# A change to a kernel

A Trainium2 kernel in raw Bass. Each change is traced through the code before it is run; then its result is given, and at the end why.

## The inputs

From the reference program:

~~~python
kernel_name = 'mk_flamingo_gated_d1_seqx_r4_5f0d0f'
~~~

The reference program's inputs, by name, type and shape:

~~~text
x: float32 [32, 112, 256]
ctx_1024: float32 [32, 375, 256]
fside_Bx16_0: float32 [32, 16]
g_xattn: float32 [1]
g_ffn: float32 [1]
L0_xattn_ln1_w: float32 [256]
L0_xattn_ln1_b: float32 [256]
L0_xattn_ln2_w: float32 [256]
L0_xattn_ln2_b: float32 [256]
L0_xattn_Wq: float32 [256, 1024]
L0_xattn_Wkv: float32 [256, 2048]
L0_xattn_Wout: float32 [1024, 256]
L0_ffn_w1: float32 [1024, 256]
L0_ffn_b1: float32 [1024]
L0_ffn_w2: float32 [256, 1024]
L0_ffn_b2: float32 [256]
~~~

## The kernel

This version passes the check below.

~~~python
import concourse.bass as bass
from concourse import mybir
F32 = mybir.dt.float32
F16 = mybir.dt.float16
ALU = mybir.AluOpType
ACT = mybir.ActivationFunctionType
X = mybir.AxisListType.X
B, SQ, D = 32, 112, 256
SK, H, DH = 375, 16, 64
INNER = H * DH
FF = 1024
P = 128
KC = D // P
IC = INNER // P
TT, TP = 3, SK // 3
KEYS = [(0, P), (P, P), (2 * P, SK - 2 * P)]
PADK = 3 * P
HALF = 512
QPAD = 128
VW = DH + 1
EPS = 1e-5
W_SCALE = 64.0
ROUND = 1.5 * 2 ** 23
QMAX = 127.0
PAIRS = H // 2
SLOTS = PAIRS
LAG = 3
PBUF = 4
JOBS = [
    (0, "V01", 0), (0, "V02", 0), (0, "O0", -1),
    (1, "K0", 1), (1, "Q1", 0), (1, "K1", 1),
    (2, "XT", -2), (2, "V10", 0), (2, "K2", 1), (2, "ZX", 1),
    (3, "F0", -2), (3, "V11", 0), (3, "K3", 1), (3, "O1", -1),
    (4, "F1", -2), (4, "K4", 1), (4, "V12", 0), (4, "HT", -3),
    (5, "WO", -1), (5, "F2", -3),
    (6, "Q0", 1), (6, "K5", 1), (6, "Z0", 2),
    (7, "Z1", 2), (7, "K6", 1), (7, "K7", 1), (7, "V00", 1),
]
WORK_BANKS = 3
assert len(JOBS) % WORK_BANKS == 0
INDEX = {name: n for n, (_, name, _) in enumerate(JOBS)}
FIRST, LAST = -2, B + 2
def bank_of(name):
    return INDEX[name] % WORK_BANKS
def alive(batch):
    return 0 <= batch < B
def is_first(it, n):
    return it == n
def uses_until(it, name):
    j = INDEX[name]
    n = sum(alive(t + off) for t in range(FIRST, it) for m, (_, _, off) in enumerate(JOBS)
            if m % WORK_BANKS == j % WORK_BANKS)
    return n + sum(alive(it + JOBS[m][2]) for m in range(j % WORK_BANKS, j + 1, WORK_BANKS))
def iterations(body, between=None):
    for it in range(FIRST, LAST + 1):
        body(it, it % 2)
        if between and it < 4:
            between(it)
def build(nc, x, ctx, fside, g_x, g_f, ln1w, ln1b, ln2w, ln2b, wq, wkv, wout, w1, b1, w2, b2, out):
    from contextlib import ExitStack
    with ExitStack() as st:
        def sb(name, shape, dt=F32):
            return st.enter_context(nc.sbuf_tensor(name, shape, dt))
        def sem(name):
            return st.enter_context(nc.semaphore(name))
        stage = sb("stage", [P, 12 * INNER])
        wkv_f = stage[:, 0:4 * INNER].rearrange("p (k n) -> p k n", k=KC)
        wq_f = stage[:, 4 * INNER:6 * INNER].rearrange("p (k n) -> p k n", k=KC)
        wout_f = stage[:, 6 * INNER:8 * INNER].rearrange("p (k n) -> p k n", k=IC)
        w1_f = stage[:, 8 * INNER:10 * INNER].rearrange("p (k n) -> p k n", k=KC)
        w2_f = stage[:, 10 * INNER:12 * INNER].rearrange("p (k n) -> p k n", k=FF // P)
        x1_b2 = stage[0:SQ, 0:B * D]
        wkv_h, wkv_l = sb("wkv_h", [P, KC, 2 * INNER], F16), sb("wkv_l", [P, KC, 2 * INNER], F16)
        wq_h, wq_l = sb("wq_h", [P, KC, INNER], F16), sb("wq_l", [P, KC, INNER], F16)
        wout_h, wout_l = sb("wout_h", [P, IC, D], F16), sb("wout_l", [P, IC, D], F16)
        w1_t, w2_t = sb("w1_t", [P, KC, FF], F16), sb("w2_t", [P, FF // P, D], F16)
        ident, ident_h = sb("ident", [P, P]), sb("ident_h", [P, P], F16)
        ones, minus_half, round_col = sb("ones", [P, P]), sb("minus_half", [P, 4]), sb("round_col", [P, 1])
        lnw1, lnb1, lnw2, lnb2 = (sb(n, [P, KC]) for n in ("lnw1", "lnb1", "lnw2", "lnb2"))
        side, side_mul, side_add = (sb(n, [P, B, IC]) for n in ("side", "side_mul", "side_add"))
        gates, tanh_x, tanh_f = sb("gates", [P, 2]), sb("tanh_x", [P, 1]), sb("tanh_f", [P, 1])
        tanh_xs = sb("tanh_xs", [P, 1])
        b1_row, b2_row = sb("b1_row", [SQ, FF]), sb("b2_row", [SQ, D])
        w_abs, w_mean, w_inv = sb("w_abs", [P, 2]), sb("w_mean", [P, 2]), sb("w_inv", [P, 2])
        ctx_in, ctx_n = sb("ctx_in", [TP, TT, D]), sb("ctx_n", [TP, TT, D])
        x_in, x_n = sb("x_in", [SQ, D]), sb("x_n", [SQ, D])
        ctx_bn, ctx_mv, ctx_ve, ctx_rs = sb("ctx_bn", [TP, TT, 6]), sb("ctx_mv", [TP, TT, 2]), sb("ctx_ve", [TP, TT]), sb("ctx_rs", [TP, TT])
        ctx_nm, ctx_nb = sb("ctx_nm", [TP, TT]), sb("ctx_nb", [TP, TT])
        x_bn, x_mv, x_ve, x_rs = sb("x_bn", [SQ, 6]), sb("x_mv", [SQ, 2]), sb("x_ve", [SQ, 1]), sb("x_rs", [SQ, 1])
        x_nm, x_nb = sb("x_nm", [SQ, 1]), sb("x_nb", [SQ, 1])
        zf, zxf = sb("zf", [P, KC, SK]), sb("zxf", [P, KC, SQ])
        z = [sb(f"z{i}", [P, 2, KC, SK], F16) for i in range(2)]
        zx = sb("zx", [P, 2, KC, SQ], F16)
        k_h, k_l = sb("k_h", [P, IC, SK], F16), sb("k_l", [P, IC, SK], F16)
        v_h, v_l = sb("v_h", [P, TT, H, VW], F16), sb("v_l", [P, TT, H, VW], F16)
        q_f = sb("q_f", [P, IC, SQ])
        q_h, q_l = sb("q_h", [P, IC, SQ], F16), sb("q_l", [P, IC, SQ], F16)
        neg_max, row_inv = sb("neg_max", [SQ, 2]), sb("row_inv", [SQ, H])
        prob = sb("prob", [SQ, 2, 2, SK])
        pn = [sb(f"pn{i}", [SQ, 2, 2, PADK], F16) for i in range(PBUF)]
        pt = [sb(f"pt{i}", [P, 2, 2, TT, QPAD], F16) for i in range(PBUF)]
        attn = sb("attn", [SQ, INNER])
        ot_h, ot_l = sb("ot_h", [P, IC, SQ], F16), sb("ot_l", [P, IC, SQ], F16)
        x_res, x1 = sb("x_res", [SQ, D]), sb("x1", [SQ, D])
        x1_bn, x1_mv, x1_ve, x1_c = sb("x1_bn", [SQ, 6]), sb("x1_mv", [SQ, 2]), sb("x1_ve", [SQ, 1]), sb("x1_c", [SQ, 1])
        xc, xr, xq = sb("xc", [SQ, D]), sb("xr", [SQ, D]), sb("xq", [SQ, D], F16)
        amax1, clip1, inv1, qs1, deq1 = (sb(n, [SQ, 1]) for n in ("amax1", "clip1", "inv1", "qs1", "deq1"))
        xqt = sb("xqt", [P, KC, SQ], F16)
        hid, hid_g, hid_r = sb("hid", [SQ, FF]), sb("hid_g", [SQ, FF]), sb("hid_r", [SQ, FF])
        hid_q = sb("hid_q", [SQ, FF], F16)
        ssq, inv_ff, eps_col, g_ms, g_ve, g_rs = (sb(n, [SQ, 1]) for n in ("ssq", "inv_ff", "eps_col", "g_ms", "g_ve", "g_rs"))
        amax2, clip2, inv2, qs2, deq2, deq2t = (sb(n, [SQ, 1]) for n in ("amax2", "clip2", "inv2", "qs2", "deq2", "deq2t"))
        hqt = sb("hqt", [P, FF // P, SQ], F16)
        y = sb("y", [SQ, D])
        ps_s = st.enter_context(nc.psum_tensor("ps_s", [P, 2, HALF], F32))
        ps_o = st.enter_context(nc.psum_tensor("ps_o", [P, 2, HALF], F32))
        work = st.enter_context(nc.psum_tensor("work", [P, WORK_BANKS, HALF], F32))
        wk_in, wv_in, wq_in, wout_in, w1_in, w2_in, ln_in, small_in = (sem(n) for n in ("wk_in", "wv_in", "wq_in", "wout_in", "w1_in", "w2_in", "ln_in", "small_in"))
        ctx_loaded, x_loaded, res_loaded, y_stored = (sem(n) for n in ("ctx_loaded", "x_loaded", "res_loaded", "y_stored"))
        consts_ready, gates_ready, side_ready, abs_ready, abs_summed, mean_ready = (sem(n) for n in (
            "consts_ready", "gates_ready", "side_ready", "abs_ready", "abs_summed", "mean_ready"))
        hi_split, lo_split, tern_rounded, tern_ready = (sem(n) for n in ("hi_split", "lo_split", "tern_rounded", "tern_ready"))
        full = [sem(f"full{b}") for b in range(WORK_BANKS)]
        evacuated = [sem(f"evacuated{b}") for b in range(WORK_BANKS)]
        hi_done = sem("hi_done")
        ctx_stats, ctx_normed, z_ready = (sem(n) for n in ("ctx_stats", "ctx_normed", "z_ready"))
        zx_ready, quant2_ready, scaled2 = sem("zx_ready"), sem("quant2_ready"), sem("scaled2")
        x1_stats, x1_rms, x1_b2_ready, xq_ready, gelu_done, hid_sq, scaled, quant_ready, g_rms, hq_ready = (sem(n) for n in (
            "x1_stats", "x1_rms", "x1_b2_ready", "xq_ready", "gelu_done", "hid_sq", "scaled", "quant_ready", "g_rms", "hq_ready"))
        scored, max_ready, exp_done, p_hi, p_lo, pv_done = (sem(n) for n in (
            "scored", "max_ready", "exp_done", "p_hi", "p_lo", "pv_done"))
        turned = [sem(f"turned{i}") for i in range(PBUF)]
        o_normed, q_ready = sem("o_normed"), sem("q_ready")
        HI_JOBS = [n for _, n, _ in JOBS if n[0] in "VK" or n in ("O0", "O1")]
        def hi_until(it, name):
            off = {n: o for _, n, o in JOBS}
            n = sum(alive(t + off[m]) for t in range(FIRST, it) for m in HI_JOBS)
            return n + sum(alive(it + off[m]) for m in HI_JOBS[:HI_JOBS.index(name) + 1])
        block = st.enter_context(nc.Block())
        @block.sync
        def _(sp):
            def load_ctx(b):
                sp.dma_start(ctx_in[:], ctx[b].rearrange("(t p) d -> p t d", p=TP)).then_inc(ctx_loaded, 16)
            def load_x(b):
                sp.dma_start(x_in[:], x[b]).then_inc(x_loaded, 16)
            load_ctx(0)
            load_x(0)
            for dst, src in ((lnw1, ln1w), (lnb1, ln1b), (lnw2, ln2w), (lnb2, ln2b)):
                sp.dma_start(dst[:], src).then_inc(ln_in, 16)
            wkv_v = wkv.rearrange("(k p) n -> p k n", p=P)
            sp.dma_start(wkv_f[:, :, 0:INNER], wkv_v[:, :, 0:INNER]).then_inc(wk_in, 16)
            sp.dma_start(gates[:, 0:1], g_x.partition_broadcast(P)).then_inc(small_in, 16)
            sp.dma_start(gates[:, 1:2], g_f.partition_broadcast(P)).then_inc(small_in, 16)
            for r in range(2):
                sp.dma_start(side[DH * r:DH * (r + 1)].rearrange("p b c -> p (b c)"),
                             fside[r:r + 1, :].partition_broadcast(DH)).then_inc(small_in, 16)
            sp.dma_start(b1_row[:], b1.partition_broadcast(SQ)).then_inc(small_in, 16)
            sp.dma_start(b2_row[:], b2.partition_broadcast(SQ)).then_inc(small_in, 16)
            sp.dma_start(wq_f, wq.rearrange("(k p) n -> p k n", p=P)).then_inc(wq_in, 16)
            sp.dma_start(wkv_f[:, :, INNER:2 * INNER], wkv_v[:, :, INNER:2 * INNER]).then_inc(wv_in, 16)
            def setup(it):
                if it == -2:
                    sp.dma_start(wout_f, wout.rearrange("(k p) n -> p k n", p=P)).then_inc(wout_in, 16)
                    sp.dma_start(w1_f, w1.rearrange("(k p) n -> p k n", p=P)).then_inc(w1_in, 16)
                    sp.dma_start(w2_f, w2.rearrange("(k p) n -> p k n", p=P)).then_inc(w2_in, 16)
            def turn(b, p):
                g = b * PAIRS + p
                sp.wait_ge(p_lo, g + 1)
                if p >= PBUF or b > 0:
                    sp.wait_ge(pv_done, g + 1 - PBUF)
                sp.dma_start_transpose(pt[p % PBUF][:].rearrange("p a h t q -> p (a h t) q")[:, :, 0:SQ],
                                       pn[p % PBUF][:].rearrange("p a h k -> p (a h k)")).then_inc(turned[p % PBUF], 16)
            def body(it, par):
                for s in range(SLOTS):
                    if s == 0 and alive(it - 1):
                        turn(it - 1, PAIRS - 1)
                    if s > 0 and alive(it):
                        turn(it, s - 1)
                    if s == 0 and alive(it - 1):
                        if it > 1:
                            sp.wait_ge(x1_b2_ready, it - 1)
                        sp.dma_start(x_res[:], x[it - 1]).then_inc(res_loaded, 16)
                    if s == 6 and alive(it + 3):
                        sp.wait_ge(ctx_normed, it + 3)
                        load_ctx(it + 3)
                        load_x(it + 3)
                    if s == 7 and alive(it - 3):
                        sp.wait_ge(evacuated[bank_of("F2")], uses_until(it, "F2"))
                        sp.dma_start(out[it - 3], y[:]).then_inc(y_stored, 16)
            iterations(body, setup)
            sp.wait_ge(y_stored, 16 * B)
        @block.gpsimd
        def _(pool):
            g = nc.gpsimd
            g.memset(minus_half[:], -0.5)
            g.memset(ones[:], 1.0)
            g.memset(round_col[:], ROUND)
            g.memset(ident[:], 0.0)
            g.memset(ident_h[:], 0.0)
            pool.drain()
            for t in (ident, ident_h):
                g.affine_select(out=t[:], in_=t[:], compare_op=ALU.not_equal, fill=1.0, base=0,
                                pattern=[[-1, P]], channel_multiplier=1)
            g.memset(v_h[:, :, :, DH:VW], 1.0)
            g.memset(v_l[:, :, :, DH:VW], 0.0)
            for t in pt:
                g.memset(t[:], 0.0)
            for t in pn:
                i = g.memset(t[:], 0.0)
            i.then_inc(consts_ready, 1)
            pool.drain()
            def setup(it):
                if it != -2:
                    return
                pool.wait_ge(small_in, 16 * 6)
                f = DH ** -0.5
                g.tensor_scalar(side_mul[:], side[:], f / W_SCALE, f / W_SCALE, ALU.mult, ALU.add)
                g.tensor_scalar(side_add[:], side[:], f, 0.0, ALU.mult, ALU.add)
                pool.wait_ge(gates_ready, 1)
                g.tensor_scalar(tanh_xs[:], tanh_x[:], 1.0 / W_SCALE, 0.0, ALU.mult, ALU.add)
                g.tensor_scalar(b2_row[:], b2_row[:], tanh_f[0:SQ, :], 0.0, ALU.mult, ALU.add).then_inc(side_ready, 1)
            def split_p(b, p):
                pool.wait_ge(p_hi, b * PAIRS + p + 1)
                g.tensor_tensor(pn[p % PBUF][:, 1, :, 0:SK], prob[:, p % 2], pn[p % PBUF][:, 0, :, 0:SK],
                                ALU.subtract).then_inc(p_lo, 1)
            def split_q(it, name):
                bank, c = bank_of(name), slice(4 * int(name[1]), 4 * int(name[1]) + 4)
                pool.wait_ge(evacuated[bank], uses_until(it, name))
                g.tensor_copy(q_h[:, c, :], q_f[:, c, :])
                pool.drain()
                g.tensor_tensor(q_l[:, c, :], q_f[:, c, :], q_h[:, c, :], ALU.subtract).then_inc(q_ready, 1)
            def split_zx(it):
                pool.wait_ge(evacuated[bank_of("ZX")], uses_until(it, "ZX"))
                g.tensor_copy(zx[:, 0], zxf[:])
                pool.drain()
                g.tensor_tensor(zx[:, 1], zxf[:], zx[:, 0], ALU.subtract).then_inc(zx_ready, 1)
            def split_z(it, k, zb):
                pool.wait_ge(evacuated[bank_of(f"Z{k}")], uses_until(it, f"Z{k}"))
                g.tensor_copy(zb[:, 0, k], zf[:, k])
                pool.drain()
                g.tensor_tensor(zb[:, 1, k], zf[:, k], zb[:, 0, k], ALU.subtract).then_inc(z_ready, 1)
            def layernorm_apply(b):
                pool.wait_ge(ctx_stats, b + 1)
                g.tensor_tensor(ctx_rs[:], ctx_ve[:], minus_half[0:TP, 0:TT], ALU.pow)
                g.tensor_tensor(x_rs[:], x_ve[:], minus_half[0:SQ, 0:1], ALU.pow)
                pool.drain()
                g.tensor_tensor(ctx_nb[:], ctx_nm[:], ctx_rs[:], ALU.mult)
                g.tensor_tensor(x_nb[:], x_nm[:], x_rs[:], ALU.mult)
                pool.drain()
            def layernorm_write(b):
                for t in range(TT):
                    g.tensor_scalar(ctx_n[:, t, :], ctx_in[:, t, :], ctx_rs[:, t:t + 1], ctx_nb[:, t:t + 1], ALU.mult, ALU.add)
                g.tensor_scalar(x_n[:], x_in[:], x_rs[:], x_nb[:], ALU.mult, ALU.add).then_inc(ctx_normed, 1)
            def body(it, par):
                for s in range(SLOTS):
                    if s == 0 and alive(it - 1):
                        split_p(it - 1, PAIRS - 1)
                    if s > 0 and alive(it):
                        split_p(it, s - 1)
                    if s == 0 and alive(it + 1):
                        split_z(it - 1, 1, z[1 - par])
                    if s == 0 and alive(it - 3):
                        pool.wait_ge(hid_sq, it - 2)
                        g.tensor_scalar(g_ve[:], ssq[:], 1.0 / FF, EPS, ALU.mult, ALU.add)
                        pool.drain()
                        g.tensor_tensor(g_rs[:], g_ve[:], minus_half[0:SQ, 0:1], ALU.pow).then_inc(g_rms, 1)
                    if s == 1 and alive(it - 2):
                        pool.wait_ge(scaled, it - 1)
                        g.tensor_scalar(xq[:], xr[:], -ROUND, 1.0, ALU.add, ALU.mult).then_inc(xq_ready, 1)
                    if s == 1 and alive(it):
                        split_q(it, "Q1")
                    if s == 3 and alive(it + 1):
                        split_zx(it)
                    if s == 3 and alive(it - 3):
                        pool.wait_ge(scaled2, it - 2)
                        g.tensor_scalar(hid_q[:], hid_r[:], -ROUND, 1.0, ALU.add, ALU.mult).then_inc(hq_ready, 1)
                    if s == 4 and alive(it + 2):
                        layernorm_apply(it + 2)
                    if s == 5 and alive(it + 2):
                        layernorm_write(it + 2)
                    if s == 6 and alive(it - 1):
                        pool.wait_ge(x1_stats, it)
                        g.tensor_tensor(x1_c[:], x1_ve[:], minus_half[0:SQ, 0:1], ALU.pow).then_inc(x1_rms, 1)
                    if s == 6 and alive(it + 1):
                        split_q(it, "Q0")
                    if s == 7 and alive(it + 2):
                        split_z(it, 0, z[par])
                    if s == 7 and alive(it - 1):
                        g.tensor_tensor(x1_b2[:, bass.ds((it - 1) * D, D)], x1[:], b2_row[:], ALU.add).then_inc(x1_b2_ready, 1)
            iterations(body, setup)
        @block.scalar
        def _(act):
            a = nc.scalar
            def split_hi(loaded, w, hi_part):
                act.wait_ge(loaded, 16)
                a.activation(hi_part, w, ACT.Identity, scale=W_SCALE).then_inc(hi_split, 1)
            split_hi(wk_in, wkv_f[:, :, 0:INNER], wkv_h[:, :, 0:INNER])
            act.wait_ge(ln_in, 16 * 4)
            def setup(it):
                if it == -2:
                    split_hi(wq_in, wq_f, wq_h[:])
                    act.wait_ge(small_in, 16 * 6)
                    a.activation(tanh_x[:], gates[:, 0:1], ACT.Tanh)
                    a.activation(tanh_f[:], gates[:, 1:2], ACT.Tanh).then_inc(gates_ready, 1)
                    split_hi(wv_in, wkv_f[:, :, INNER:2 * INNER], wkv_h[:, :, INNER:2 * INNER])
            def hi(it, name, dst, src):
                b = bank_of(name)
                act.wait_ge(full[b], uses_until(it, name))
                a.activation(dst, src, ACT.Identity, scale=1.0 / W_SCALE if name[0] in "VK" else 1.0).then_inc(hi_done, 1)
            def job(it, name, b):
                bank = bank_of(name)
                if name[0] == "V":
                    half, t = int(name[1]), int(name[2])
                    r = slice(0, KEYS[t][1])
                    hi(it, name, v_h[r, t, half * 8:half * 8 + 8, 0:DH], work[r, bank, :].rearrange("p (h d) -> p h d", d=DH))
                if name[0] == "K":
                    hi(it, name, k_h[:, int(name[1]), :], work[:, bank, 0:SK])
                if name[0] == "O":
                    c = 4 * int(name[1])
                    hi(it, name, ot_h[:, c:c + 4, :], work[:, bank, 0:4 * SQ].rearrange("p (c q) -> p c q", c=4))
                if name[0] == "Q":
                    act.wait_ge(full[bank], uses_until(it, name))
                    for m in range(4):
                        c = 4 * int(name[1]) + m
                        mul, add = (t[:].rearrange("p b c -> p (b c)")[:, bass.ds(b * IC + c, 1)] for t in (side_mul, side_add))
                        i = a.activation(q_f[:, c, :], work[:, bank, m * SQ:(m + 1) * SQ], ACT.Identity, bias=add, scale=mul)
                    i.then_inc(evacuated[bank], 1)
                if name in ("Z0", "Z1"):
                    c = int(name[1])
                    act.wait_ge(full[bank], uses_until(it, name))
                    a.activation(zf[:, c, :], work[:, bank, 0:SK], ACT.Identity, bias=lnb1[:, c:c + 1],
                                 scale=lnw1[:, c:c + 1]).then_inc(evacuated[bank], 1)
                if name == "ZX":
                    act.wait_ge(full[bank], uses_until(it, name))
                    for c in range(KC):
                        i = a.activation(zxf[:, c, :], work[:, bank, c * SQ:(c + 1) * SQ], ACT.Identity, bias=lnb2[:, c:c + 1],
                                         scale=lnw2[:, c:c + 1])
                    i.then_inc(evacuated[bank], 1)
            def p_high(b, p):
                g = b * PAIRS + p
                act.wait_ge(exp_done, g + 1)
                if p >= PBUF or b > 0:
                    n = b * (PAIRS // PBUF) + p // PBUF
                    act.wait_ge(turned[p % PBUF], 16 * n)
                a.activation(pn[p % PBUF][:, 0, :, 0:SK], prob[:, p % 2], ACT.Identity).then_inc(p_hi, 1)
            def before_pair(it, s):
                if is_first(it, 0) and s == 3:
                    split_hi(wout_in, wout_f, wout_h[:])
                if is_first(it, 1) and s in (1, 2):
                    w = (w1_f, w2_f)[s - 1]
                    act.wait_ge(mean_ready, 1)
                    a.activation(w, w, ACT.Identity, bias=round_col[:], scale=w_inv[:, s - 1:s]).then_inc(tern_rounded, 1)
                if s == 0 and alive(it - 3):
                    a.activation(hid[:], hid_g[:], ACT.Square, accum_out=ssq[:]).then_inc(hid_sq, 1)
                if s == 1 and alive(it - 2):
                    act.wait_ge(quant_ready, it - 1)
                    a.activation(xr[:], xc[:], ACT.Identity, bias=round_col[0:SQ, :], scale=qs1[:]).then_inc(scaled, 1)
                if s == 3 and alive(it - 3):
                    act.wait_ge(quant2_ready, it - 2)
                    a.activation(hid_r[:], hid_g[:], ACT.Identity, bias=round_col[0:SQ, :],
                                 scale=qs2[:]).then_inc(scaled2, 1)
                if s == 5 and alive(it - 2):
                    act.wait_ge(evacuated[bank_of("F1")], uses_until(it, "F1"))
                    if alive(it - 3):
                        act.wait_ge(scaled2, it - 2)
                    a.activation(hid_g[:], hid[:], ACT.Gelu).then_inc(gelu_done, 1)
            def body(it, par):
                act.drain()
                for s in range(SLOTS):
                    before_pair(it, s)
                    if alive(it):
                        g = it * PAIRS + s
                        act.wait_ge(max_ready, g + 1)
                        if s >= 2 or it > 0:
                            act.wait_ge(p_lo, g - 1)
                        for h in range(2):
                            e = a.activation(prob[:, s % 2, h, :], ps_s[0:SQ, h, 0:SK], ACT.Exp, bias=neg_max[:, h:h + 1])
                        e.then_inc(exp_done, 1)
                    slot_jobs = [(name, off) for slot, name, off in JOBS if slot == s]
                    for n, (name, off) in enumerate(slot_jobs):
                        if alive(it + off):
                            job(it, name, it + off)
                        if n == 0 and alive(it):
                            p_high(it, s)
            iterations(body, setup)
        @block.vector
        def _(dve):
            v = nc.vector
            def split_lo(n, w, hi_part, lo_part):
                dve.wait_ge(hi_split, n)
                for k in range(w.shape[1]):
                    i = v.scalar_tensor_tensor(out=lo_part[:, k, :], in0=w[:, k, :], scalar=W_SCALE, in1=hi_part[:, k, :],
                                               op0=ALU.mult, op1=ALU.subtract)
                i.then_inc(lo_split, 1)
            def setup(it):
                if it == -2:
                    dve.wait_ge(side_ready, 1)
                if it == 0:
                    dve.wait_ge(abs_summed, 1)
                    v.tensor_scalar(w_mean[:], ps_o[:, 0, 4 * VW:4 * VW + 2], 1.0 / (FF * D), 1e-5, ALU.mult, ALU.max)
                    dve.drain()
                    v.reciprocal(w_inv[:], w_mean[:]).then_inc(mean_ready, 1)
            def prepare_weights(it, s):
                if is_first(it, -2) and s == 6:
                    split_lo(1, wkv_f[:, :, 0:INNER], wkv_h[:, :, 0:INNER], wkv_l[:, :, 0:INNER])
                if is_first(it, -1) and s == 1:
                    split_lo(2, wq_f, wq_h, wq_l)
                if is_first(it, -1) and s == 3:
                    split_lo(3, wkv_f[:, :, INNER:2 * INNER], wkv_h[:, :, INNER:2 * INNER], wkv_l[:, :, INNER:2 * INNER])
                if is_first(it, 0) and s in (2, 3):
                    dve.wait_ge((w1_in, w2_in)[s - 2], 16)
                    v.tensor_reduce(w_abs[:, s - 2:s - 1], (w1_f, w2_f)[s - 2].rearrange("p a b -> p (a b)"), X, ALU.add,
                                    apply_absolute_value=True).then_inc(abs_ready, 1)
                if is_first(it, 0) and s == 6:
                    split_lo(4, wout_f.rearrange("p (a k) n -> p a (k n)", a=2), wout_h[:].rearrange("p (a k) n -> p a (k n)", a=2),
                             wout_l[:].rearrange("p (a k) n -> p a (k n)", a=2))
                if is_first(it, 1) and s in (2, 4):
                    w = (w1_f, w2_f)[s // 2 - 1]
                    dve.wait_ge(tern_rounded, s // 2)
                    v.tensor_scalar(w, w, ROUND, 1.0, ALU.subtract, ALU.min)
                if is_first(it, 1) and s in (3, 6):
                    v.tensor_scalar((w1_t, w2_t)[s // 3 - 1][:], (w1_f, w2_f)[s // 3 - 1], -1.0, None,
                                    ALU.max).then_inc(tern_ready, 1)
            def evac_done(ins, name):
                ins.then_inc(evacuated[bank_of(name)], 1)
            def lo(it, name, dst, src, hi_part):
                dve.wait_ge(hi_done, hi_until(it, name))
                evac_done(v.scalar_tensor_tensor(out=dst, in0=src, scalar=1.0 / W_SCALE if name[0] in "VK" else 1.0,
                                                 in1=hi_part, op0=ALU.mult, op1=ALU.subtract), name)
            def heads(half):
                return ps_o[0:SQ, :, 0:4 * VW].rearrange("p b (h e) -> p b h e", e=VW)
            def invert_sums(b, half):
                n = H // 2
                dve.wait_ge(pv_done, b * PAIRS + 4 * (half + 1))
                v.reciprocal(row_inv[:, n * half:n * (half + 1)].rearrange("p (b h) -> p b h", b=2), heads(half)[:, :, :, DH])
            def normalise_heads(b, half):
                n = H // 2
                dve.drain()
                v.tensor_tensor(attn[:, half * HALF:(half + 1) * HALF].rearrange("p (b h d) -> p b h d", b=2, d=DH),
                                heads(half)[:, :, :, 0:DH],
                                row_inv[:, n * half:n * (half + 1)].rearrange("p (b h) -> p b h", b=2).unsqueeze(3).broadcast_to([SQ, 2, n // 2, DH]),
                                ALU.mult).then_inc(o_normed, 1)
            def job(it, name, b):
                bank = bank_of(name)
                if name[0] in "VKO":
                    if name[0] == "V":
                        half, t = int(name[1]), int(name[2])
                        r, c = slice(0, KEYS[t][1]), slice(half * 8, half * 8 + 8)
                        lo(it, name, v_l[r, t, c, 0:DH], work[r, bank, :].rearrange("p (h d) -> p h d", d=DH), v_h[r, t, c, 0:DH])
                    elif name[0] == "K":
                        c = int(name[1])
                        lo(it, name, k_l[:, c, :], work[:, bank, 0:SK], k_h[:, c, :])
                    else:
                        c = 4 * int(name[1])
                        lo(it, name, ot_l[:, c:c + 4, :], work[:, bank, 0:4 * SQ].rearrange("p (c q) -> p c q", c=4),
                           ot_h[:, c:c + 4, :])
                    return
                if name[0] in "QZ":
                    return
                if name == "WO":
                    dve.wait_ge(res_loaded, 16 * (b + 1))
                if name == "F2" and b > 0:
                    dve.wait_ge(y_stored, 16 * b)
                dve.wait_ge(full[bank], uses_until(it, name))
                if name == "WO":
                    i = v.scalar_tensor_tensor(out=x1[:], in0=work[0:SQ, bank, 0:D], scalar=tanh_xs[0:SQ, :], in1=x_res[:],
                                               op0=ALU.mult, op1=ALU.add)
                    evac_done(i, name)
                if name == "XT":
                    evac_done(v.tensor_scalar(xqt[:].rearrange("p c q -> p (c q)"),
                                              work[:, bank, :].bitcast(F16)[:, 0:KC * SQ], -QMAX - 1, QMAX, ALU.max, ALU.min), name)
                if name in ("F0", "F1"):
                    c = slice(int(name[1]) * HALF, (int(name[1]) + 1) * HALF)
                    i = v.scalar_tensor_tensor(out=hid[:, c], in0=work[0:SQ, bank, :], scalar=deq1[:], in1=b1_row[:, c],
                                               op0=ALU.mult, op1=ALU.add)
                    evac_done(i, name)
                if name == "HT":
                    evac_done(v.tensor_scalar(hqt[:].rearrange("p c q -> p (c q)"),
                                              work[:, bank, :].bitcast(F16)[:, 0:FF // P * SQ], -QMAX - 1, QMAX, ALU.max, ALU.min), name)
                if name == "F2":
                    dve.wait_ge(x1_b2_ready, b + 1)
                    evac_done(v.scalar_tensor_tensor(out=y[:], in0=work[0:SQ, bank, 0:D], scalar=deq2t[:], in1=x1_b2[:, bass.ds(b * D, D)],
                                                     op0=ALU.mult, op1=ALU.add), name)
            def bn_ctx(b, tiles):
                if tiles[0] == 0:
                    dve.wait_ge(ctx_loaded, 16 * (b + 1))
                for t in tiles:
                    v.bn_stats(ctx_bn[:, t, :], ctx_in[:, t, :])
            def bn_x(b):
                dve.wait_ge(x_loaded, 16 * (b + 1))
                v.bn_stats(x_bn[:], x_in[:])
            def layernorm_stats(b):
                for t in range(TT):
                    v.bn_aggr(ctx_mv[:, t, :], ctx_bn[:, t, :])
                v.bn_aggr(x_mv[:], x_bn[:])
                dve.drain()
                v.tensor_scalar(ctx_ve[:], ctx_mv[:, :, 1], EPS, None, ALU.add)
                v.tensor_scalar(ctx_nm[:], ctx_mv[:, :, 0], -1.0, None, ALU.mult)
                v.tensor_scalar(x_nm[:], x_mv[:, 0:1], -1.0, None, ALU.mult)
                v.tensor_scalar(x_ve[:], x_mv[:, 1:2], 1.0 + EPS, EPS * EPS, ALU.mult, ALU.add).then_inc(ctx_stats, 1)
            def x1_statistics(b):
                v.bn_stats(x1_bn[:], x1[:])
                dve.drain()
                v.bn_aggr(x1_mv[:], x1_bn[:])
                dve.drain()
                v.tensor_scalar(x1_ve[:], x1_mv[:, 1:2], 1.0 + EPS, EPS * EPS, ALU.mult, ALU.add).then_inc(x1_stats, 1)
                v.tensor_scalar(xc[:], x1[:], x1_mv[:, 0:1], None, ALU.subtract)
                dve.drain()
                v.tensor_reduce(amax1[:], xc[:], X, ALU.max, apply_absolute_value=True)
            def hidden_max(b):
                dve.wait_ge(gelu_done, b + 1)
                v.tensor_reduce(amax2[:], hid_g[:], X, ALU.max, apply_absolute_value=True)
            def scales(rms_ready, b, amax, rms, clip, inv, qs, deq, n):
                dve.wait_ge(rms_ready, b + 1)
                v.tensor_scalar(clip[:], amax[:], rms[:], 1e-5, ALU.mult, ALU.max)
                dve.drain()
                v.reciprocal(inv[:], clip[:])
                v.tensor_scalar(deq[:], clip[:], 1.0 / QMAX, w_mean[0:SQ, n:n + 1], ALU.mult, ALU.mult)
                dve.drain()
                if n:
                    v.tensor_scalar(deq2t[:], deq2[:], tanh_f[0:SQ, :], None, ALU.mult)
                i = v.scalar_tensor_tensor(out=qs[:], in0=inv[:], scalar=QMAX, in1=rms[:], op0=ALU.mult, op1=ALU.mult)
                i.then_inc(quant2_ready if n else quant_ready, 1)
            EARLY = (2, 3, 4)
            def before_jobs(it, s):
                prepare_weights(it, s)
                if s == 0 and alive(it + 2):
                    bn_ctx(it + 2, (0, 1))
                if s == 6 and alive(it - 1):
                    x1_statistics(it - 1)
            def after_first_job(it, s):
                if s == 2 and alive(it + 2):
                    bn_ctx(it + 2, (2,))
                    bn_x(it + 2)
                if s == 3 and alive(it + 2):
                    layernorm_stats(it + 2)
                if s == 7 and alive(it - 2):
                    hidden_max(it - 2)
            def after_jobs(it, s):
                if s == 1 and alive(it - 3):
                    scales(g_rms, it - 3, amax2, g_rs, clip2, inv2, qs2, deq2, 1)
                if s == 7 and alive(it - 1):
                    scales(x1_rms, it - 1, amax1, x1_c, clip1, inv1, qs1, deq1, 0)
            def body(it, par):
                for s in range(SLOTS):
                    dve.drain()
                    if alive(it):
                        dve.wait_ge(scored, it * PAIRS + s + 1)
                        v.tensor_reduce(neg_max[:], ps_s[0:SQ, :, 0:SK], X, ALU.max, negate=True).then_inc(max_ready, 1)
                    if s == 2 and alive(it - 1):
                        invert_sums(it - 1, 1)
                    if s == 6 and alive(it):
                        invert_sums(it, 0)
                    slot_jobs = [(name, off) for slot, name, off in JOBS if slot == s]
                    if s in EARLY:
                        name, off = slot_jobs.pop(0)
                        if alive(it + off):
                            job(it, name, it + off)
                    if s == 2 and alive(it - 1):
                        normalise_heads(it - 1, 1)
                    if s == 6 and alive(it):
                        normalise_heads(it, 0)
                    before_jobs(it, s)
                    if s in EARLY:
                        after_first_job(it, s)
                    for n, (name, off) in enumerate(slot_jobs):
                        if alive(it + off):
                            job(it, name, it + off)
                        if n == 0 and s not in EARLY:
                            after_first_job(it, s)
                    after_jobs(it, s)
            iterations(body, setup)
        @block.tensor
        def _(pe):
            t_ = nc.tensor
            def three(dst, pairs):
                for n, (sh, sl, mh, ml) in enumerate(pairs):
                    t_.matmul(dst, sh, mh, start=(n == 0), stop=False)
                    t_.matmul(dst, sh, ml, start=False, stop=False)
                    i = t_.matmul(dst, sl, mh, start=False, stop=(n == len(pairs) - 1))
                return i
            def results(it, names, but=None):
                last = {bank_of(n): n for n in sorted(names, key=INDEX.get)}
                for bank, n in last.items():
                    if bank != but:
                        pe.wait_ge(evacuated[bank], uses_until(it, n))
            def score(b, p):
                if p > 0 or b > 0:
                    pe.wait_ge(exp_done, b * PAIRS + p)
                results(b - 1, [f"K{p}"])
                if p % 4 == 0:
                    pe.wait_ge(q_ready, 2 * b + 1 + p // 4)
                rows = [slice(DH * h, DH * (h + 1)) for h in range(2)]
                for n, (q, k) in enumerate(((q_h, k_h), (q_h, k_l), (q_l, k_h))):
                    for h, r in enumerate(rows):
                        i = t_.matmul(ps_s[0:SQ, h, 0:SK], q[r, p, :], k[r, p, :], start=(n == 0), stop=(n == 2))
                i.then_inc(scored, 1)
            def apply(b, p):
                n = b * (PAIRS // PBUF) + p // PBUF + 1
                pe.wait_ge(turned[p % PBUF], 16 * n)
                if p % 4 == 0:
                    if p > 0 or b > 0:
                        pe.wait_ge(o_normed, 2 * b + p // 4)
                    if p == 0:
                        results(b - 1, ["V00"])
                        results(b, ["V01", "V02"])
                    else:
                        results(b, ["V10", "V11", "V12"])
                ptb = pt[p % PBUF]
                for h in range(2):
                    head = 2 * p + h
                    o = ps_o[:, head % 8 // 4, head % 4 * VW:(head % 4 + 1) * VW]
                    i = three(o, [(ptb[0:n_k, 0, h, t, :], ptb[0:n_k, 1, h, t, :], v_h[0:n_k, t, head, :], v_l[0:n_k, t, head, :])
                                  for t, (_, n_k) in enumerate(KEYS)])
                i.then_inc(pv_done, 1)
            def job(it, name, b, par):
                bank = bank_of(name)
                w = work[:, bank, :]
                wh = w.bitcast(F16)
                n = uses_until(it, name)
                if n > 1:
                    pe.wait_ge(evacuated[bank], n - 1)
                if name[0] == "K":
                    zb = z[1 - par]
                    if name == "K0":
                        pe.wait_ge(z_ready, 2 * b + 2)
                    c = slice(int(name[1]) * P, (int(name[1]) + 1) * P)
                    i = three(w[:, 0:SK], [(wkv_h[:, k, c], wkv_l[:, k, c], zb[:, 0, k, :], zb[:, 1, k, :]) for k in range(KC)])
                if name[0] == "V":
                    zb = z[1 - par] if name == "V00" else z[par]
                    half, t = int(name[1]), int(name[2])
                    c = slice(INNER + half * HALF, INNER + (half + 1) * HALF)
                    k0, n_k = KEYS[t]
                    r = slice(k0, k0 + n_k)
                    i = three(w[0:n_k, :], [(zb[:, 0, k, r], zb[:, 1, k, r], wkv_h[:, k, c], wkv_l[:, k, c]) for k in range(KC)])
                if name[0] == "Q":
                    pe.wait_ge(zx_ready, b + 1)
                    for m in range(4):
                        c0 = 4 * int(name[1]) + m
                        c = slice(c0 * P, (c0 + 1) * P)
                        i = three(w[:, m * SQ:(m + 1) * SQ],
                                  [(wq_h[:, k, c], wq_l[:, k, c], zx[:, 0, k, :], zx[:, 1, k, :]) for k in range(KC)])
                if name in ("Z0", "Z1"):
                    if name == "Z0":
                        pe.wait_ge(ctx_normed, b + 1)
                    c = int(name[1])
                    for t in range(TT):
                        i = t_.transpose(w[:, t * TP:(t + 1) * TP], ctx_n[:, t, c * P:(c + 1) * P], ident[0:TP, 0:TP])
                if name == "ZX":
                    for c in range(KC):
                        i = t_.transpose(w[:, c * SQ:(c + 1) * SQ], x_n[:, c * P:(c + 1) * P], ident[0:SQ, 0:SQ])
                if name in ("O0", "O1"):
                    pe.wait_ge(o_normed, 2 * b + 1 + int(name[1]))
                    for m in range(4):
                        c = 4 * int(name[1]) + m
                        i = t_.transpose(w[:, m * SQ:(m + 1) * SQ], attn[:, c * P:(c + 1) * P], ident[0:SQ, 0:SQ])
                if name == "WO":
                    results(it - 1, ["O0"], bank)
                    results(it, ["O1"], bank)
                    i = three(w[0:SQ, 0:D], [(ot_h[:, c, :], ot_l[:, c, :], wout_h[:, c, :], wout_l[:, c, :]) for c in range(IC)])
                if name == "XT":
                    pe.wait_ge(xq_ready, b + 1)
                    for c in range(KC):
                        i = t_.transpose(wh[:, c * SQ:(c + 1) * SQ], xq[:, c * P:(c + 1) * P], ident_h[0:SQ, 0:SQ])
                if name in ("F0", "F1"):
                    results(it, ["XT"], bank)
                    c = slice(int(name[1]) * HALF, (int(name[1]) + 1) * HALF)
                    for k in range(KC):
                        i = t_.matmul(w[0:SQ, :], xqt[:, k, :], w1_t[:, k, c], start=(k == 0), stop=(k == KC - 1))
                if name == "HT":
                    pe.wait_ge(hq_ready, b + 1)
                    for c in range(FF // P):
                        i = t_.transpose(wh[:, c * SQ:(c + 1) * SQ], hid_q[:, c * P:(c + 1) * P], ident_h[0:SQ, 0:SQ])
                if name == "F2":
                    results(it, ["HT"], bank)
                    for c in range(FF // P):
                        i = t_.matmul(w[0:SQ, 0:D], hqt[:, c, :], w2_t[:, c, :], start=(c == 0), stop=(c == FF // P - 1))
                i.then_inc(full[bank], 1)
            def setup(it):
                if it == -2:
                    pe.wait_ge(lo_split, 1)
                if it == 0:
                    pe.wait_ge(lo_split, 4)
                    pe.wait_ge(abs_ready, 2)
                    t_.matmul(ps_o[:, 0, 4 * VW:4 * VW + 2], ones[:], w_abs[:], start=True, stop=True).then_inc(abs_summed, 1)
                    pe.wait_ge(mean_ready, 1)
                if it == 1:
                    pe.wait_ge(tern_ready, 2)
            def body(it, par):
                for s in range(SLOTS):
                    if s < LAG and alive(it - 1):
                        apply(it - 1, PAIRS - LAG + s)
                    if s >= LAG and alive(it):
                        apply(it, s - LAG)
                    if alive(it):
                        score(it, s)
                    if is_first(it, -1) and s == 6:
                        pe.wait_ge(lo_split, 3)
                    for slot, name, off in JOBS:
                        if slot == s and alive(it + off):
                            job(it, name, it + off, par)
            pe.wait_ge(consts_ready, 1)
            iterations(body, setup)
def kernel(**inputs):
    import numpy as np
    import concourse.bacc as bacc
    from concourse.bass_utils import run_bass_kernel_spmd
    def cols(a):
        return np.ascontiguousarray(np.asarray(a).reshape(KC, P).T)
    i = {k: np.asarray(v) for k, v in inputs.items()}
    laid = {
        "x": i["x"], "ctx": i["ctx_1024"],
        "fside": i["fside_Bx16_0"].reshape(B, IC, 2).transpose(2, 0, 1).reshape(2, B * IC),
        "g_x": i["g_xattn"].reshape(1, 1), "g_f": i["g_ffn"].reshape(1, 1),
        "ln1w": cols(i["L0_xattn_ln1_w"]), "ln1b": cols(i["L0_xattn_ln1_b"]),
        "ln2w": cols(i["L0_xattn_ln2_w"]), "ln2b": cols(i["L0_xattn_ln2_b"]),
        "wq": i["L0_xattn_Wq"], "wkv": i["L0_xattn_Wkv"], "wout": i["L0_xattn_Wout"],
        "w1": i["L0_ffn_w1"].T, "b1": i["L0_ffn_b1"].reshape(1, FF),
        "w2": i["L0_ffn_w2"].T, "b2": i["L0_ffn_b2"].reshape(1, D),
    }
    nc = bacc.Bacc("TRN2", target_bir_lowering=False, num_devices=1)
    arrays, args = {}, []
    for name, a in laid.items():
        a = np.ascontiguousarray(a)
        arrays[f"in_{name}"] = a
        args.append(nc.dram_tensor(f"in_{name}", a.shape, mybir.dt.from_np(a.dtype), kind="ExternalInput").ap())
    args.append(nc.dram_tensor("out_0", (B, SQ, D), F32, kind="ExternalOutput").ap())
    build(nc, *args)
    r = run_bass_kernel_spmd(nc, [arrays], core_ids=[0])
    return r.results[0]["out_0"]
~~~

## The check

Each version is built for the chip and then run in the instruction-level simulator with its race detector on. The run must end, and the outputs must be finite and agree with the reference within bounds. A version can fail by a data race, a semaphore race, a deadlock, NaN or inf, wrong values, a read of memory that it has not written, or a refusal by the build. The simulator fills memory that was never written with NaN and refuses most reads of bytes that still belong to an earlier tile. The race detector takes semaphore waits and drains, with what follows from them, as order. Queue order serves between TensorE's matmuls and transposes, except in the row-tile case below; on another engine it does not order a compute instruction's write after an earlier compute instruction's read, whatever the distance. It also counts as data races, when nothing orders them, two engines on one PSUM bank and 32-partition quadrant, reads included; two matmuls from different row tiles of one tiling mode into one bank and quadrant; and two Pool instructions in which different Q7 cores both read or both write the same 16 partitions, the cores being counted from each operand's start partition. A wait on an engine's compute instruction covers its earlier compute instructions. Most reads of SBUF or PSUM bytes last written under another tensor's name are refused, padding included.

## Change 1, to the kernel above

~~~diff
--- before.py
+++ after.py
@@ -42,6 +42,11 @@
 FIRST, LAST = -2, B + 2
 def bank_of(name):
     return INDEX[name] % WORK_BANKS
+def in_time(s):
+    return [(name, off) for slot, name, off in JOBS if slot == s][:-1]
+def held_over(it, s):
+    t, s = (it, s - 1) if s else (it - 1, SLOTS - 1)
+    return (t,) + [(name, off) for slot, name, off in JOBS if slot == s][-1]
 def alive(batch):
     return 0 <= batch < B
 def is_first(it, n):
@@ -367,6 +372,9 @@
             def body(it, par):
                 act.drain()
                 for s in range(SLOTS):
+                    t, name, off = held_over(it, s)
+                    if t >= FIRST and alive(t + off):
+                        job(t, name, t + off)
                     before_pair(it, s)
                     if alive(it):
                         g = it * PAIRS + s
@@ -376,8 +384,7 @@
                         for h in range(2):
                             e = a.activation(prob[:, s % 2, h, :], ps_s[0:SQ, h, 0:SK], ACT.Exp, bias=neg_max[:, h:h + 1])
                         e.then_inc(exp_done, 1)
-                    slot_jobs = [(name, off) for slot, name, off in JOBS if slot == s]
-                    for n, (name, off) in enumerate(slot_jobs):
+                    for n, (name, off) in enumerate(in_time(s)):
                         if alive(it + off):
                             job(it, name, it + off)
                         if n == 0 and alive(it):
@@ -533,6 +540,7 @@
                     bn_ctx(it + 2, (2,))
                     bn_x(it + 2)
                 if s == 3 and alive(it + 2):
+                    dve.drain()
                     layernorm_stats(it + 2)
                 if s == 7 and alive(it - 2):
                     hidden_max(it - 2)
@@ -543,7 +551,6 @@
                     scales(x1_rms, it - 1, amax1, x1_c, clip1, inv1, qs1, deq1, 0)
             def body(it, par):
                 for s in range(SLOTS):
-                    dve.drain()
                     if alive(it):
                         dve.wait_ge(scored, it * PAIRS + s + 1)
                         v.tensor_reduce(neg_max[:], ps_s[0:SQ, :, 0:SK], X, ALU.max, negate=True).then_inc(max_ready, 1)
@@ -551,7 +558,10 @@
                         invert_sums(it - 1, 1)
                     if s == 6 and alive(it):
                         invert_sums(it, 0)
-                    slot_jobs = [(name, off) for slot, name, off in JOBS if slot == s]
+                    t, name, off = held_over(it, s)
+                    if t >= FIRST and alive(t + off):
+                        job(t, name, t + off)
+                    slot_jobs = in_time(s)
                     if s in EARLY:
                         name, off = slot_jobs.pop(0)
                         if alive(it + off):
~~~

### Trace

Step 1. The hunks in order.
- Helpers: `in_time(s)` gives a slot's jobs without the last; `held_over(it, s)` gives the last job of the slot before, with its iteration. No memory is touched.
- ScalarE `body`: the held job runs first in the slot, before `before_pair` and the Exp; `work` banks, `full`, `hi_done` and `evacuated` are concerned.
- ScalarE loop: in-time jobs only; `p_high` stays after the first.
- VectorE `after_first_job`: `dve.drain()` before `layernorm_stats` at s == 3.
- VectorE `body`: the `dve.drain()` at the head of every slot goes.
- VectorE `body`: the held job runs after the max and `invert_sums`; the rest is `in_time`.

Step 2. Helpers. The last jobs are O0, K1, ZX, O1, HT, F2, Z0 and V00. Every slot has at least two jobs, so slot 5 gives [WO] and `p_high` at n == 0 still runs once per slot. `held_over(it, 0)` returns `(it - 1, "V00", 1)`, and `t >= FIRST` drops the trip before -2. At it = 34 the unserved V00 belongs to batch 35, which is dead. No job is lost.

Step 3. Does delaying a job starve TensorE? Its order is unchanged. Banks are index mod 3. HT (17, bank 2) is now evacuated in VectorE slot 5 after the max, which needs `scored` for slot 5. TensorE issues `score(it, 5)` before its slot-5 jobs, so F2's `results(it, ["HT"], bank)` can be met. O0's previous bank-2 user is V00, held to slot 0 after the max of slot 0; `score(it, 0)` comes before O0. On ScalarE, ZX is evacuated at the start of slot 3 and `split_zx` waits in slot 3. Z0 is evacuated at the start of slot 7, and Pool's `split_z(it, 0, ...)` is at s == 7. V00 is needed by `apply(it, 0)` at s == 3. No cycle appears.

Step 4. Do the counts still match? Within ScalarE and within VectorE the jobs keep JOBS order, since a held job comes before the next slot's in-time ones. `hi_until` and `uses_until` count in that order, so values such as `full[bank]` keep their meaning. In `setup(0)` TensorE waits for `mean_ready`, given by VectorE's own setup without V00. That closes too.

Step 5. The removed drain. Which VectorE reads of VectorE results relied on it? The Trainium skill says of VectorE that the pipeline flush after an op does not make a same-engine read-after-write safe; a semaphore is wanted. So each pair needs a drain or a chain of waits. `ctx_bn` and `x_bn`, written at s = 0 and 2 and read at s = 3, are served by the new drain, which stands before `v.bn_aggr`. `row_inv` has the drain in `normalise_heads`.

Step 6. x1: WO in slot 5 writes `out=x1[:]`; `v.bn_stats(x1_bn[:], x1[:])` reads it at s == 6. On a middle trip, it = 10, `normalise_heads(10, 0)` runs at s == 6 before `before_jobs`, and its `dve.drain()` orders the pair. On it = 32 `alive(32)` is false, so there is no max and no `normalise_heads(32, 0)`, while `alive(31)` still calls `x1_statistics(31)`. Between WO and `bn_stats` stands only the held F2 of batch 29. Its waits are `y_stored`, `full[1]` and `x1_b2_ready >= 30`. TensorE's F2 waited for HT's evacuation, which VectorE issued before WO, and bank 1's previous live use is O1, older still. Pool's `x1_b2_ready` 30 comes from it = 30. None of them covers the WO write. The pair is unordered.

Step 7. w1_f at it = 1. At s = 2, after the drain in `normalise_heads(0, 1)`, VectorE issues `v.tensor_scalar(w, w, ROUND, 1.0, ALU.subtract, ALU.min)`. At s = 3 `before_jobs` reads `w1_f` into `w1_t`, ahead of the new drain, which sits in `after_first_job`. Between them are three `bn_stats` on the context/x tiles, V10 and K2 low parts, and the max. Could a wait cover the write? The first later VectorE increments are `evacuated[1]` by V10 and `evacuated[2]` by K2. Before `scored` for (1, 3), TensorE runs V10, K2 and ZX, which wait for Q1 (ScalarE), K1 (held, issued before the write) and K0; `apply(1, 0)` waits for `o_normed` 2, also earlier. ScalarE's high part of K2 waits on TensorE only. F0 is dead at it = 1. So nothing returns to VectorE after the write, and this read is unordered too, at an earlier point of the program.

The intermediate-operation count needs correcting: `bn_ctx(3, (2,))` is one and `bn_x` one, so there are two `bn_stats`. The finding stands. The skill reports that one intervening op hid the stale value on the chip in its trial; the check, however, takes waits and drains as order, and neither is here.

Step 8. w2_f, written at s = 4 and read at s = 6 of it = 1, passes the drain of `normalise_heads(1, 0)`. It is ordered.

Step 9. amax1 is reduced last in `x1_statistics` and read in `scales` at s == 7; `x1_stats` is incremented before that reduce, so `x1_rms` does not cover it. On a middle trip K5's evacuation, K6 on TensorE, ScalarE's `hi_done` and VectorE's wait for K6 happen to close it. At it = 31 batch 32 is dead, K5 and K6 vanish, and max and `hidden_max` bring no covering wait. amax2 from s = 7 of it = 33, read at s == 1 of it = 34, is likewise bare, since `g_rms` follows `hid_sq` from ScalarE's Square only.

Step 10. Operands are the same as before, with no new buffers or shapes, so the build has nothing new to refuse. Values in simulated in-order execution would likely stay right.

Step 11. Weighing. Deadlock, counts and legality close. The faults are missing orders on VectorE: `w1_f` at it = 1 first, then `amax1` at it = 31, then `x1` at it = 32, then `amax2` at it = 34. They hold on every schedule, because no wait leads back. The forecast is a data race reported on SBUF, most likely on the ternary weights in `stage`. The one doubt is whether the detector forgives a same-engine read after write at some distance; the `x1` pair is only one instruction apart.

Verdict before the run: it fails with a data race (chance of passing: 8 in 100).

### Result

The version failed with a data race.

~~~text
RaceCondition: Single-core race (core 0)
READ(stage) without proper synchronization with prior op WRITE(stage) which is DVE instruction #94, but this READ is only synchronized with DVE instructions through #93.
Prior Instruction I-6767 : DVE TensorScalarPtr wait:S[tern_rounded]>=1 out=[dt.float32@stage_set+8192:[[12288, 128], [1, 2048]]] in=[dt.float32@stage_set+8192:[[12288, 128], [1, 2048]], 12582912, 1] op0=AluOpType.subtract reverse0=False op1=AluOpType.min reverse1=False apply_transpose=False is_tensor_scalar_addr=False is_scalar_tensor_tensor=False is_tensor_tensor_scan=False negate_second_output=False 
Current Instruction I-6777 : DVE TensorScalarPtr out=[dt.float16@w1_t_set:[[2048, 128], [1, 2048]]] in=[dt.float32@stage_set+8192:[[12288, 128], [1, 2048]], -1] op0=AluOpType.max reverse0=False op1=AluOpType.bypass reverse1=False apply_transpose=False is_tensor_scalar_addr=False is_scalar_tensor_tensor=False is_tensor_tensor_scan=False negate_second_output=False  update:S[tern_ready]++1
~~~

## Trying a fix

Step 7 found it: write I-6767, DVE #94, is the `ALU.subtract` on `w1_f` (offset 8192), and read I-6777, covered only through #93, fills `w1_t`. The same slip stands for `amax1` and `amax2` (step 9) and `x1` (step 6); each gets a drain before its reader.

~~~diff
--- before.py
+++ after.py
@@ -427,4 +427,5 @@
                     v.tensor_scalar(w, w, ROUND, 1.0, ALU.subtract, ALU.min)
                 if is_first(it, 1) and s in (3, 6):
+                    dve.drain()
                     v.tensor_scalar((w1_t, w2_t)[s // 3 - 1][:], (w1_f, w2_f)[s // 3 - 1], -1.0, None,
                                     ALU.max).then_inc(tern_ready, 1)
@@ -507,4 +508,5 @@
                 v.tensor_scalar(x_ve[:], x_mv[:, 1:2], 1.0 + EPS, EPS * EPS, ALU.mult, ALU.add).then_inc(ctx_stats, 1)
             def x1_statistics(b):
+                dve.drain()
                 v.bn_stats(x1_bn[:], x1[:])
                 dve.drain()
@@ -520,4 +522,5 @@
             def scales(rms_ready, b, amax, rms, clip, inv, qs, deq, n):
                 dve.wait_ge(rms_ready, b + 1)
+                dve.drain()
                 v.tensor_scalar(clip[:], amax[:], rms[:], 1e-5, ALU.mult, ALU.max)
                 dve.drain()
~~~

Each drain stands directly between the earlier VectorE writes and the reader: `w1_t`, `bn_stats` of `x1`, and `clip` from either `amax`. `deq1` has the inner drain of `scales`; `deq2t` reaches F2 through `quant2_ready`, `scaled2`, `hq_ready` and HT's `full`, even at it = 34. Counts, waits and space stay as they are, and a drain waits on no other engine. The remaining risk is a further pair, or a late deadlock, hidden behind the first message. Chance of passing: 88 in 100.

The patched version passed the check.

The run confirms that the pair in the message is closed and nothing behind it fails the check; the patched version was not run on a chip. The patch cures the fault with real order. No run tested the drains for `x1`, `amax1` and `amax2` alone. Some are redundant: at s == 6 `normalise_heads(it, 0)` already drains on trips with a live batch. The held-over jobs and undrained slot heads stay.

## Why change 1 failed

The deciding rule is the check's: a VectorE read of an earlier VectorE write needs a drain or a chain of waits. In the passing kernel the `dve.drain()` at the head of every slot supplied it for each pair that crosses a slot boundary.

Chip harm is unclear: the Trainium skill's VectorE page reports stale reads between consecutive operations, gone with one intervening. Here five intervene: two `bn_stats`, the V10 and K2 low parts, and the max.

The trace in hindsight. Step 7 decided it, naming the pair and the drain that comes too late. Its "three `bn_stats`" is false: there are two, as the same step corrects. The doubt of step 11, whether distance on one queue excuses a same-engine read after write, is settled for this pair: five instructions between do not. The later pairs, `amax1` at it = 31, `x1` at it = 32 and `amax2` at it = 34, follow from the printed code, but no run reported them: the first stopped earlier, and the patched version had them drained.

To carry over. When a drain at the head of a VectorE loop is moved to one place inside it, list every pair of VectorE accesses to the same bytes in different slots of which at least one is a write, one-time weight preparation and final trips included, and find the drain or returning wait between each pair.
